# Per-block output store, and reordering of the expert-weight transposes and their waits on the tensor engine before the FFN output projection

A Trainium2 kernel in raw Bass, reviewed for correctness before it was run.

## The reference

~~~python
import numpy as np
import jax
import jax.numpy as jnp
def _softmax(x, axis=-1):
    return jax.nn.softmax(x, axis=axis)
def _gelu(x):
    return jax.nn.gelu(x, approximate=True)
def _silu(x):
    return jax.nn.silu(x)
def _sigmoid(x):
    return jax.nn.sigmoid(x)
def _layernorm(x, axis=-1, eps=1e-05):
    m = jnp.mean(x, axis=axis, keepdims=True)
    v = jnp.var(x, axis=axis, keepdims=True)
    return (x - m) / jnp.sqrt(v + eps)
def _scatter_add(tgt, idx, src, axis=0):
    return tgt.at[idx].add(src)
def _segment_sum(src, seg, n):
    return jax.ops.segment_sum(src, seg, n)
kernel_name = 'mk_gnn_ffn_d1_gnn_r32_15f210'
def setup_inputs(seed: int=0):
    np.random.seed(seed)
    _w = jnp.asarray
    def _rec_inputs():
        import jax
        import jax.numpy as jnp
        _gk = jax.random.key(seed)
        x = -0.0001538 + 1 * jax.random.normal(jax.random.fold_in(_gk, 1), (256, 768), jnp.float32)
        src = jax.random.randint(jax.random.fold_in(_gk, 2), (8192,), 0, 256, jnp.int32)
        dst = jax.random.randint(jax.random.fold_in(_gk, 3), (8192,), 0, 256, jnp.int32)
        _o = jnp.argsort(dst, stable=True)
        src = src[_o]
        dst = dst[_o]
        return (x, src, dst)
    x, src, dst = _rec_inputs()
    def _L0_gnn_setup():
        import jax, jax.numpy as jnp
        import numpy as np
        NEG_SLOPE = 0.2
        EPS = 1e-16
        N_NODES = 256
        N_EDGES = 2048
        D_IN = 768
        D_HID = 768
        H1 = 8
        H2 = 1
        def gat_layer(x, W, a_s, a_d, b, edge_index, concat):
            n = x.shape[0]
            H, C = a_s.shape
            h = (x @ W).reshape(n, H, C)
            src, dst = (edge_index[0], edge_index[1])
            alpha_s = jnp.einsum('nhc,hc->nh', h, a_s)
            alpha_d = jnp.einsum('nhc,hc->nh', h, a_d)
            e = jax.nn.leaky_relu(alpha_s[src] + alpha_d[dst], NEG_SLOPE)
            m = jax.ops.segment_max(e, dst, num_segments=n)
            e = jnp.exp(e - m[dst])
            denom = jax.ops.segment_sum(e, dst, num_segments=n)
            alpha = e / (denom[dst] + EPS)
            msg = h[src] * alpha[:, :, None]
            out = jax.ops.segment_sum(msg, dst, num_segments=n)
            out = out.reshape(n, H * C) if concat else out.mean(axis=1)
            return out + b
        key = jax.random.key(seed)
        ks = jax.random.split(key, 10)
        x = jax.random.normal(ks[0], (N_NODES, D_IN), dtype=jnp.float32)
        edge_list = jax.random.randint(ks[1], (2, N_EDGES), 0, N_NODES, dtype=jnp.int32)
        s = 0.05
        W1 = jax.random.normal(ks[2], (D_IN, H1 * D_HID), dtype=jnp.float32) * s
        a_src1 = jax.random.normal(ks[3], (H1, D_HID), dtype=jnp.float32) * s
        a_dst1 = jax.random.normal(ks[4], (H1, D_HID), dtype=jnp.float32) * s
        b1 = jnp.zeros((H1 * D_HID,), dtype=jnp.float32)
        W2 = jax.random.normal(ks[5], (H1 * D_HID, H2 * D_HID), dtype=jnp.float32) * s
        a_src2 = jax.random.normal(ks[6], (H2, D_HID), dtype=jnp.float32) * s
        a_dst2 = jax.random.normal(ks[7], (H2, D_HID), dtype=jnp.float32) * s
        b2 = jnp.zeros((H2 * D_HID,), dtype=jnp.float32)
        return {'x': x, 'W1': W1, 'a_src1': a_src1, 'a_dst1': a_dst1, 'b1': b1, 'W2': W2, 'a_src2': a_src2, 'a_dst2': a_dst2, 'b2': b2, 'edge_list': edge_list}
    _L0_gnn_all = _L0_gnn_setup()
    _L0_gnn_in = {k: v for k, v in _L0_gnn_all.items() if k in ('W1', 'a_src1', 'a_dst1', 'b1', 'W2', 'a_src2', 'a_dst2', 'b2')}
    del _L0_gnn_all
    def _L0_ffn_setup():
        import jax, jax.numpy as jnp
        import numpy as np
        B, S, D, F = (2, 512, 768, 96)
        L, H, DK = (4, 12, 64)
        E, K = (8, 2)
        NB, MAXD = (32, 128)
        MOE_LAYERS = (1, 3)
        EPS = 1e-06
        def t5_layer_norm(x, w):
            var = jnp.mean(x * x, axis=-1, keepdims=True)
            return w * x * jax.lax.rsqrt(var + EPS)
        def relative_position_bias(rel_emb, seq_len):
            ctx = jnp.arange(seq_len)[:, None]
            mem = jnp.arange(seq_len)[None, :]
            rel = mem - ctx
            nb = NB // 2
            buckets = (rel > 0).astype(jnp.int32) * nb
            n = jnp.abs(rel)
            max_exact = nb // 2
            is_small = n < max_exact
            nf = jnp.maximum(n, 1).astype(jnp.float32)
            large = max_exact + (jnp.log(nf / max_exact) / np.log(MAXD / max_exact) * (nb - max_exact)).astype(jnp.int32)
            large = jnp.minimum(large, nb - 1)
            buckets = buckets + jnp.where(is_small, n, large)
            return rel_emb[buckets].transpose(2, 0, 1)[None]
        def moe_ffn(x2d, gw, w1, w2):
            logits = x2d @ gw
            vals, idx = jax.lax.top_k(logits, K)
            gsc = jax.nn.softmax(vals, axis=-1)
            T = x2d.shape[0]
            cw = jnp.zeros((T, E), x2d.dtype).at[jnp.arange(T)[:, None], idx].add(gsc)
            def body(acc, xs):
                w1e, w2e, cwe = xs
                y = jax.nn.gelu(x2d @ w1e, approximate=False) @ w2e
                return (acc + cwe[:, None] * y, None)
            out, _ = jax.lax.scan(body, jnp.zeros_like(x2d), (w1, w2, cw.T))
            return out
        key = jax.random.key(seed)
        ks = list(jax.random.split(key, 16))
        def nrm(k, shape, scale=0.02):
            return jax.random.normal(k, shape, jnp.float32) * scale
        M = len(MOE_LAYERS)
        return {'x': nrm(ks[0], (B, S, D), 1.0), 'attn_q': nrm(ks[1], (L, D, H * DK)), 'attn_k': nrm(ks[2], (L, D, H * DK)), 'attn_v': nrm(ks[3], (L, D, H * DK)), 'attn_o': nrm(ks[4], (L, H * DK, D)), 'ffn_wi': nrm(ks[5], (L, D, F)), 'ffn_wo': nrm(ks[6], (L, F, D)), 'ln1': jnp.ones((L, D), jnp.float32), 'ln2': jnp.ones((L, D), jnp.float32), 'ln_f': jnp.ones((D,), jnp.float32), 'rel_emb': nrm(ks[7], (NB, H), 0.1), 'gate_w': nrm(ks[8], (M, D, E)), 'moe_w1': nrm(ks[9], (M, E, D, F)), 'moe_w2': nrm(ks[10], (M, E, F, D))}
    _L0_ffn_all = _L0_ffn_setup()
    _L0_ffn_in = {k: v for k, v in _L0_ffn_all.items() if k in ('attn_q', 'attn_k', 'attn_v', 'attn_o', 'ffn_wi', 'ffn_wo', 'ln1', 'ln2', 'ln_f', 'rel_emb', 'gate_w', 'moe_w1', 'moe_w2')}
    del _L0_ffn_all
    return {'x': x, 'src': src, 'dst': dst, 'L0_gnn_W1': _L0_gnn_in['W1'], 'L0_gnn_a_src1': _L0_gnn_in['a_src1'], 'L0_gnn_a_dst1': _L0_gnn_in['a_dst1'], 'L0_gnn_b1': _L0_gnn_in['b1'], 'L0_gnn_W2': _L0_gnn_in['W2'], 'L0_gnn_a_src2': _L0_gnn_in['a_src2'], 'L0_gnn_a_dst2': _L0_gnn_in['a_dst2'], 'L0_gnn_b2': _L0_gnn_in['b2'], 'L0_ffn_attn_q': _L0_ffn_in['attn_q'], 'L0_ffn_attn_k': _L0_ffn_in['attn_k'], 'L0_ffn_attn_v': _L0_ffn_in['attn_v'], 'L0_ffn_attn_o': _L0_ffn_in['attn_o'], 'L0_ffn_ffn_wi': _L0_ffn_in['ffn_wi'], 'L0_ffn_ffn_wo': _L0_ffn_in['ffn_wo'], 'L0_ffn_ln1': _L0_ffn_in['ln1'], 'L0_ffn_ln2': _L0_ffn_in['ln2'], 'L0_ffn_ln_f': _L0_ffn_in['ln_f'], 'L0_ffn_rel_emb': _L0_ffn_in['rel_emb'], 'L0_ffn_gate_w': _L0_ffn_in['gate_w'], 'L0_ffn_moe_w1': _L0_ffn_in['moe_w1'], 'L0_ffn_moe_w2': _L0_ffn_in['moe_w2']}
def reference(x, src, dst, L0_gnn_W1, L0_gnn_a_src1, L0_gnn_a_dst1, L0_gnn_b1, L0_gnn_W2, L0_gnn_a_src2, L0_gnn_a_dst2, L0_gnn_b2, L0_ffn_attn_q, L0_ffn_attn_k, L0_ffn_attn_v, L0_ffn_attn_o, L0_ffn_ffn_wi, L0_ffn_ffn_wo, L0_ffn_ln1, L0_ffn_ln2, L0_ffn_ln_f, L0_ffn_rel_emb, L0_ffn_gate_w, L0_ffn_moe_w1, L0_ffn_moe_w2):
    import jax
    import jax.numpy as jnp
    def _L0_gnn_ref(x, W1, a_src1, a_dst1, b1, W2, a_src2, a_dst2, b2, edge_list):
        import jax, jax.numpy as jnp
        import numpy as np
        NEG_SLOPE = 0.2
        EPS = 1e-16
        N_NODES = 256
        N_EDGES = 2048
        D_IN = 768
        D_HID = 768
        H1 = 8
        H2 = 1
        def gat_layer(x, W, a_s, a_d, b, edge_index, concat):
            n = x.shape[0]
            H, C = a_s.shape
            h = (x @ W).reshape(n, H, C)
            src, dst = (edge_index[0], edge_index[1])
            alpha_s = jnp.einsum('nhc,hc->nh', h, a_s)
            alpha_d = jnp.einsum('nhc,hc->nh', h, a_d)
            e = jax.nn.leaky_relu(alpha_s[src] + alpha_d[dst], NEG_SLOPE)
            m = jax.ops.segment_max(e, dst, num_segments=n)
            e = jnp.exp(e - m[dst])
            denom = jax.ops.segment_sum(e, dst, num_segments=n)
            alpha = e / (denom[dst] + EPS)
            msg = h[src] * alpha[:, :, None]
            out = jax.ops.segment_sum(msg, dst, num_segments=n)
            out = out.reshape(n, H * C) if concat else out.mean(axis=1)
            return out + b
        h = gat_layer(x, W1, a_src1, a_dst1, b1, edge_list, concat=True)
        h = jax.nn.elu(h)
        out = gat_layer(h, W2, a_src2, a_dst2, b2, edge_list, concat=True)
        return out
    def _L0_ffn_ref(x, attn_q, attn_k, attn_v, attn_o, ffn_wi, ffn_wo, ln1, ln2, ln_f, rel_emb, gate_w, moe_w1, moe_w2):
        import jax, jax.numpy as jnp
        import numpy as np
        B, S, D, F = (2, 512, 768, 96)
        L, H, DK = (4, 12, 64)
        E, K = (8, 2)
        NB, MAXD = (32, 128)
        MOE_LAYERS = (1, 3)
        EPS = 1e-06
        def t5_layer_norm(x, w):
            var = jnp.mean(x * x, axis=-1, keepdims=True)
            return w * x * jax.lax.rsqrt(var + EPS)
        def relative_position_bias(rel_emb, seq_len):
            ctx = jnp.arange(seq_len)[:, None]
            mem = jnp.arange(seq_len)[None, :]
            rel = mem - ctx
            nb = NB // 2
            buckets = (rel > 0).astype(jnp.int32) * nb
            n = jnp.abs(rel)
            max_exact = nb // 2
            is_small = n < max_exact
            nf = jnp.maximum(n, 1).astype(jnp.float32)
            large = max_exact + (jnp.log(nf / max_exact) / np.log(MAXD / max_exact) * (nb - max_exact)).astype(jnp.int32)
            large = jnp.minimum(large, nb - 1)
            buckets = buckets + jnp.where(is_small, n, large)
            return rel_emb[buckets].transpose(2, 0, 1)[None]
        def moe_ffn(x2d, gw, w1, w2):
            logits = x2d @ gw
            vals, idx = jax.lax.top_k(logits, K)
            gsc = jax.nn.softmax(vals, axis=-1)
            T = x2d.shape[0]
            cw = jnp.zeros((T, E), x2d.dtype).at[jnp.arange(T)[:, None], idx].add(gsc)
            def body(acc, xs):
                w1e, w2e, cwe = xs
                y = jax.nn.gelu(x2d @ w1e, approximate=False) @ w2e
                return (acc + cwe[:, None] * y, None)
            out, _ = jax.lax.scan(body, jnp.zeros_like(x2d), (w1, w2, cw.T))
            return out
        b, s, d = x.shape
        bias = relative_position_bias(rel_emb, s)
        h = x
        mi = 0
        for i in range(L):
            nx = t5_layer_norm(h, ln1[i])
            q = (nx @ attn_q[i]).reshape(b, s, H, DK)
            k = (nx @ attn_k[i]).reshape(b, s, H, DK)
            v = (nx @ attn_v[i]).reshape(b, s, H, DK)
            scores = jnp.einsum('bqhd,bkhd->bhqk', q, k) + bias
            attn = jax.nn.softmax(scores, axis=-1)
            ctx = jnp.einsum('bhqk,bkhd->bqhd', attn, v).reshape(b, s, H * DK)
            h = h + ctx @ attn_o[i]
            nx = t5_layer_norm(h, ln2[i])
            y = jax.nn.relu(nx @ ffn_wi[i]) @ ffn_wo[i]
            if i in MOE_LAYERS:
                y = y + moe_ffn(nx.reshape(-1, d), gate_w[mi], moe_w1[mi], moe_w2[mi]).reshape(b, s, d)
                mi += 1
            h = h + y
        return t5_layer_norm(h, ln_f)
    edge_index = jnp.stack([src, dst])
    x = x + _L0_gnn_ref(_layernorm(x, axis=-1), L0_gnn_W1, L0_gnn_a_src1, L0_gnn_a_dst1, L0_gnn_b1, L0_gnn_W2, L0_gnn_a_src2, L0_gnn_a_dst2, L0_gnn_b2, edge_index)
    x = x + _L0_ffn_ref(_layernorm(x, axis=-1)[None], L0_ffn_attn_q, L0_ffn_attn_k, L0_ffn_attn_v, L0_ffn_attn_o, L0_ffn_ffn_wi, L0_ffn_ffn_wo, L0_ffn_ln1, L0_ffn_ln2, L0_ffn_ln_f, L0_ffn_rel_emb, L0_ffn_gate_w, L0_ffn_moe_w1, L0_ffn_moe_w2)[0]
    return x
_drawn_inputs = setup_inputs
def setup_inputs(seed=0):
    import zlib
    import numpy as np
    out = dict(_drawn_inputs(seed))
    spreads = {'L0_gnn_b1': (0.0, 0.1),
     'L0_gnn_b2': (0.0, 0.1),
     'L0_ffn_ln1': (1.0, 0.2),
     'L0_ffn_ln2': (1.0, 0.6),
     'L0_ffn_ln_f': (1.0, 0.2)}
    factors = {'L0_ffn_rel_emb': 8.0, 'L0_ffn_gate_w': 2.716}
    for name, (base, spread) in spreads.items():
        noise = np.random.default_rng([zlib.crc32(name.encode()), seed]).standard_normal(out[name].shape)
        drawn = base * np.exp(spread * noise) if base else spread * noise
        out[name] = jnp.asarray(drawn.astype(out[name].dtype))
    for name, factor in factors.items():
        out[name] = (out[name] * factor).astype(out[name].dtype)
    return out
~~~

## The kernel before

This version passed the check below.

Parts that the change does not touch are left out, as marked.

~~~python
from contextlib import ExitStack, contextmanager
import numpy as np
import concourse.bass as bass
from concourse import mybir
F32 = mybir.dt.float32
F32R = mybir.dt.float32r
BF16 = mybir.dt.bfloat16
I32 = mybir.dt.int32
ALU = mybir.AluOpType
ACT = mybir.ActivationFunctionType
AX = mybir.AxisListType.X
P = 128
N = 256
NB = N // P
D = 768
KC = D // P
HALF = D // 2
SLAB = KC * HALF
E = 8192
EC = E // P
GH = 8
L = 4
H = 12
DK = 64
F = 96
NE = 8
NBUCKET = 32
RING = 4
GNN_SLABS = 4 * GH
PAIR_SLABS = 24
SLABS = GNN_SLABS + L // 2 * PAIR_SLABS + 2
REL = 2 * N - 1
BW = REL - P + 1
MASKED = -1e30
BIG = 3e38
FIRST_POS = (0, 10)
WI_POS = (8, 18)
WO_POS = (9, 23)
WI_WIDTH = (F, F + NE)
W1_POS, W2_POS = 19, 21
AHEAD = 2
POOL_SPLITS = ((7, 10, 11), (17, 20, 21, 22, 24, 25))
LAST_BANKS = (6, 4, 5)
EXPERT_BANK = (2, 1, 3, 0, 1, 2)
PB = 4
# ... lines 46 to 60 left out
def build(nc, x, src, dst, slabs, avec, a2, b1c, b2, ln1c, ln2c, lnf, rel, ident_in,
          iota_in, buckets_in, earlier_in, out):
    with ExitStack() as ctx:
        def sb(name, shape, dt=F32):
            return ctx.enter_context(nc.sbuf_tensor(name, shape, dt))
        def sem(name):
            return ctx.enter_context(nc.semaphore(name))
# ... lines 68 to 87 left out
        with ExitStack() as gctx:
            def gsb(name, shape, dt=F32):
                return gctx.enter_context(nc.sbuf_tensor(name, shape, dt))
# ... lines 91 to 131 left out
        rms_row = sb("rms_row", [P, N])
        final = v_nat
        ssq4 = sb("ssq4", [P, NB, 2])
        ssq = sb("ssq", [P, NB])
# ... lines 136 to 149 left out
        bank = [ctx.enter_context(nc.psum_tensor(f"bank{b}", [P, 512], F32)) for b in range(8)]
        dist_dram = nc.dram_tensor("dist_dram", (P, H, REL), F32, kind="Internal").ap()
# ... lines 152 to 158 left out
        bias_loaded = sem("bias_loaded")
        out_stored = sem("out_stored")
        pool_const = sem("pool_const")
        rs_ready = sem("rs_ready")
# ... lines 163 to 165 left out
        slab_used = sem("slab_used")
        nx_ready = sem("nx_ready")
        res_ready = sem("res_ready")
        sq_ready = sem("sq_ready")
        nxT_full = sem("nxT_full")
        spread_ready = sem("spread_ready")
        row2_full = sem("row2_full")
        rms_row_ready = sem("rms_row_ready")
        act_hi_ready = sem("act_hi_ready")
        act_lo_ready = sem("act_lo_ready")
        vec_ready = sem("vec_ready")
        onehot_ready = sem("onehot_ready")
        onehot_used = sem("onehot_used")
        count_full = sem("count_full")
        count_ready = sem("count_ready")
        mask_ready = sem("mask_ready")
        dist_full = sem("dist_full")
        dist_ready = sem("dist_ready")
        h_part = sem("h_part")
        h_ready = sem("h_ready")
        alpha_ready = sem("alpha_ready")
        row_ready = sem("row_ready")
        row_full = sem("row_full")
        gmax_ready = sem("gmax_ready")
        gexp_ready = sem("gexp_ready")
        gp_ready = sem("gp_ready")
        gpT_full = sem("gpT_full")
        gpT_ready = sem("gpT_ready")
        agg_full = sem("agg_full")
        y_ready = sem("y_ready")
        elu_min_ready = sem("elu_min_ready")
        elu_exp_ready = sem("elu_exp_ready")
        elu_ready = sem("elu_ready")
        hid_hi_ready = sem("hid_hi_ready")
        hid_lo_ready = sem("hid_lo_ready")
        agg2_full = sem("agg2_full")
        qk_part = sem("qk_part")
        qk_ready = sem("qk_ready")
        v_part = sem("v_part")
        v_ready = sem("v_ready")
        s_full = sem("s_full")
        max_ready = sem("max_ready")
        exp_ready = sem("exp_ready")
        p_ready = sem("p_ready")
        pT_full = sem("pT_full")
        pT_ready = sem("pT_ready")
        ctx_full = sem("ctx_full")
        ctx_hi_ready = sem("ctx_hi_ready")
        ctx_lo_ready = sem("ctx_lo_ready")
        o_part = sem("o_part")
        base_ready = sem("base_ready")
        base_hi_ready = sem("base_hi_ready")
        base_lo_ready = sem("base_lo_ready")
        logitT_ready = sem("logitT_ready")
        logit_full = sem("logit_full")
        lmax_ready = sem("lmax_ready")
        gexp2_ready = sem("gexp2_ready")
        cw_ready = sem("cw_ready")
        cwx_ready = sem("cwx_ready")
        cwT_full = sem("cwT_full")
        m_part = sem("m_part")
        scaled_ready = sem("scaled_ready")
        gelu_ready = sem("gelu_ready")
        weighted_ready = sem("weighted_ready")
        m_hi_ready = sem("m_hi_ready")
        m_lo_ready = sem("m_lo_ready")
        out_part = sem("out_part")
        final_ready = sem("final_ready")
        dve_step = sem("dve_step")
        xv = x.rearrange("(b p) d -> p b d", p=P)
        ov = out.rearrange("(b p) d -> p b d", p=P)
        def slab_shape(pos):
            if pos in WI_POS:
                return P, KC * WI_WIDTH[WI_POS.index(pos)]
            if pos in WO_POS:
                return F, D
            return P, SLAB
        def halves(b):
            return bank[b][:, :].rearrange("p (c n) -> p c n", c=2)
        def turned(c):
            return halves(4 + 2 * (c // 3) + (c % 3 + 1) // 2)[:, (c % 3 + 1) % 2, :]
        def cols(half):
            return slice(half * HALF, (half + 1) * HALF)
        def pair_round(it, pos):
            return it * (PAIR_SLABS // RING) + (GNN_SLABS // RING + pos // RING + 1)
        def pair_slab(it, pos):
            return it * PAIR_SLABS + (GNN_SLABS + pos)
        block = ctx.enter_context(nc.Block())
        @block.sync
        def _(sp):
            sp.dma_start(res[:, 0, :], xv[:, 0, :]).then_inc(x_loaded, 16)
            sp.dma_start(res[:, 1, :], xv[:, 1, :]).then_inc(x1_loaded, 16)
            sp.dma_start(ident[:, :], ident_in).then_inc(x1_loaded, 16)
            for r in range(RING):
                sp.dma_start(raw[:, r, :], slabs[r]).then_inc(raw_loaded[r], 16)
            with sp.Fori(1, GH) as k:
                for r in range(RING):
                    sp.wait_ge(lo_ready[r], k)
                    sp.dma_start(raw[:, r, :], slabs[k * 4 + r]).then_inc(raw_loaded[r], 16)
            def load_pos(it, pos):
                rows, n = slab_shape(pos)
                r = pos % RING
                sp.wait_ge(lo_ready[r], pair_round(it, pos) - 1)
                sp.dma_start(raw[0:rows, r, 0:n], slabs[pair_slab(it, pos), 0:rows, 0:n])\
                    .then_inc(raw_loaded[r], 16)
            for pos in range(AHEAD):
                load_pos(0, pos)
            with sp.Fori(0, L // 2) as it:
                for pos in range(AHEAD, PAIR_SLABS + AHEAD):
                    load_pos(it, pos)
            sp.wait_ge(final_ready, 2)
            sp.dma_start(ov, final[:, :, :]).then_inc(out_stored, 16)
            sp.wait_ge(out_stored, 16)
        @block.gpsimd
        def _(pool):
            pool.dma_start(idx_i[:, 0, :], src.rearrange("(p c) -> p c", p=P)).then_inc(idx_loaded, 16)
            pool.dma_start(idx_i[:, 1, :], dst.rearrange("(p c) -> p c", p=P)).then_inc(idx_loaded, 16)
            pool.dma_start(iota[:, :], iota_in.partition_broadcast(P)).then_inc(idx_loaded, 16)
            nc.gpsimd.memset(zeros[:, :], 0.0).then_inc(pool_const, 1)
            nc.gpsimd.memset(minus_half[:, :], -0.5).then_inc(pool_const, 1)
            pool.wait_ge(pool_const, 2)
            def power(n):
                pool.wait_ge(rs_ready, n)
                nc.gpsimd.tensor_tensor(rs_out[:, :], rs_in[:, :], minus_half[:, :], ALU.pow)\
                    .then_inc(rstd_ready, 1)
            def head_vectors(i, source):
                pool.dma_start(av[:, :, :], source.partition_broadcast(P)).then_inc(av_loaded, 16)
            def split(r, hi, rows=P, n=SLAB):
                pool.wait_ge(hi_ready, hi)
                nc.gpsimd.tensor_tensor(w_lo[0:rows, r, 0:n], raw[0:rows, r, 0:n],
                                        w_hi[0:rows, r, 0:n].bitcast(F32), ALU.subtract)\
                    .then_inc(lo_ready[r], 1)
            def split_pos(it, pos):
                split(pos % RING, pair_slab(it, pos + 1), *slab_shape(pos))
            power(1)
            head_vectors(0, avec[0])
            for slab in range(1, RING):
                split(slab, slab + 1)
            pool.wait_ge(alpha_ready, 1)
            head_vectors(1, avec[1])
            pool.wait_ge(dist_ready, 1)
            pool.dma_start(dist_dram.rearrange("p h r -> h p r"),
                           dist[:, :].unsqueeze(1).to_broadcast([H, P, REL])).then_inc(dist_stored, 16)
            for r in range(2):
                split(r, RING + r + 1)
            with pool.Fori(2, GH) as i:
                pool.wait_ge(alpha_ready, i)
                head_vectors(i, avec[i])
                split(3, i * 4)
            pool.wait_ge(alpha_ready, GH)
            head_vectors(GH, a2)
            split(3, GH * 4)
            power(2)
            pool.wait_ge(agg2_full, 4)
            pool.wait_ge(dist_stored, 16)
            skew = bass.AP(tensor=dist_dram.tensor, offset=dist_dram.offset + P - 1,
                           ap=[[H * REL - 1, P], [REL, H], [1, BW]])
            pool.dma_start(bias[:, :, :], skew).then_inc(bias_loaded, 16)
            pool.dma_start(lnf_sb[:, :], lnf.partition_broadcast(P)).then_inc(bias_loaded, 16)
            power(3)
            with pool.Fori(0, L // 2) as it:
                for par in range(2):
                    for pos in POOL_SPLITS[par][:2]:
                        split_pos(it, pos)
                    power(it * 4 + (2 * par + 4))
                    for pos in POOL_SPLITS[par][2:]:
                        split_pos(it, pos)
                    power(it * 4 + (2 * par + 5))
        @block.scalar
        def _(act):
            for t, s_ in ((b1_sb, b1c), (ln1_sb, ln1c), (ln2_sb, ln2c),
                          (rel_sb, rel), (buckets, buckets_in)):
                act.dma_start(t[:, :], s_).then_inc(small_loaded, 16)
            act.dma_start(b2_sb[:, :], b2.partition_broadcast(P)).then_inc(small_loaded, 16)
            act.dma_start(earlier[:, :, :], earlier_in.partition_broadcast(P)).then_inc(small_loaded, 16)
            def split(k, r, rows=P, n=SLAB, first=False):
                act.wait_ge(raw_loaded[r], 16 * (k + 1))
                if not first:
                    act.wait_ge(slab_used, k * 4 + (r - 3))
                nc.scalar.activation(w_hi[0:rows, r, 0:n], raw[0:rows, r, 0:n], ACT.Copy)\
                    .then_inc(hi_ready, 1)
            def split_pos(it, pos):
                split(it * (PAIR_SLABS // 4) + (GNN_SLABS // 4 + pos // 4), pos % 4, *slab_shape(pos))
            def act_high(m, half, weight=None):
                for c in range(3 * half, 3 * half + 3):
                    if c % 3 < 2:
                        act.wait_ge(nxT_full, m * 4 + (2 * half + c % 3 + 1))
                    if weight is None:
                        ins = nc.scalar.activation(act_hi[:, c, :], turned(c), ACT.Copy)
                    else:
                        ins = nc.scalar.activation(act_hi[:, c, :], turned(c), ACT.Copy, scale=weight(c))
                    ins.then_inc(act_hi_ready, 1)
            def h_copy(i, g, slab, buf, b):
                half, tok = divmod(g, 2)
                if tok == 0:
                    act.wait_ge(h_part, i * 2 + (half + 1))
                else:
                    act.wait_ge(slab_used, slab + (half + 1))
                nc.scalar.activation(h_nat[:, buf, tok, cols(half)], bank[b][:, 0:HALF], ACT.Copy)\
                    .then_inc(h_ready, 1)
            def row_spread(i):
                act.wait_ge(alpha_ready, i + 1)
                nc.scalar.activation(srcrow[:, :, :],
                                     alpha[:, 0, :].unsqueeze(2).to_broadcast([P, NB, P]),
                                     ACT.Copy).then_inc(row_ready, 1)
            def graph_exp(i):
                act.wait_ge(gmax_ready, i + 1)
                for b in range(NB):
                    nc.scalar.activation(z_sb[:, b, :], e_sb[:, b, :], ACT.Exp, scale=-1.0,
                                         bias=gmax[:, b:b + 1]).then_inc(gexp_ready, 1)
            def graph_pT(i):
                act.wait_ge(gpT_full, i + 1)
                nc.scalar.activation(gpT[:, :, :], halves(7), ACT.Copy).then_inc(gpT_ready, 1)
            def elu_bias(i, p, banks=(6, 7, 6)):
                act.wait_ge(agg_full, i * 3 + (p + 1))
                if p == 2:
                    act.wait_ge(elu_ready, i * 3 + 1)
                for c in range(2):
                    col = i * KC + (2 * p + c)
                    nc.scalar.activation(elu_y[:, p % 2, c, :], halves(banks[p])[:, c, :], ACT.Identity,
                                         bias=b1_sb[:, bass.ds(col, 1)]).then_inc(y_ready, 1)
            def elu_exp(i, p):
                act.wait_ge(elu_min_ready, i * 3 + (p + 1))
# ... lines 389 to 496 left out
            with act.Fori(0, L // 2) as it:
                for par in range(2):
# ... lines 499 to 517 left out
                    for hd in range(H):
                        probT_copy(ly, hd)
                        if hd + 2 < H:
                            scores_exp(ly, hd + 2)
                        if hd % 2 == 0 and hd >= 2:
                            context_high(ly, hd // 2 - 1)
                    context_high(ly, H // 2 - 1)
# ... lines 525 to 546 left out
                    for b in range(NB):
                        nc.scalar.activation(cwx[:, b, :].rearrange("p (e f) -> p e f", e=NE),
                                             cw[:, b, :].unsqueeze(2).to_broadcast([P, NE, F]),
                                             ACT.Copy).then_inc(cwx_ready, 1)
                    def expert_gelu(f):
                        act.wait_ge(scaled_ready, it * KC + (f + 1))
# ... lines 553 to 571 left out
        def _(dve):
# ... lines 573 to 621 left out
            def graph_max(i):
                dve.wait_ge(row_full, i + 1)
                dve.wait_ge(alpha_ready, i + 1)
                if not (isinstance(i, int) and i == 0):
                    dve.wait_ge(gpT_full, i)
                for b in range(NB):
# ... lines 628 to 825 left out
            with own.loop(0, L // 2, 2 * dense + 11) as it:
                for par in range(2):
# ... lines 828 to 848 left out
                    for hd in range(H):
                        scores_norm(ly, hd)
                        if hd + 3 < H:
                            scores_max(ly, hd + 3)
                        if hd % 2 == 1 and hd >= 3:
                            context_low(ly, (hd - 3) // 2)
                    context_low(ly, H // 2 - 1)
# ... lines 856 to 863 left out
                    if par == 0:
                        dve.wait_ge(base_hi_ready, ly + 1)
                        nc.vector.scalar_tensor_tensor(hid_lo[0:F, KC, :], bank[0][0:F, 0:N], 0.0,
                                                       hid_hi[0:F, KC, :].bitcast(F32), ALU.max, ALU.subtract)\
                            .then_inc(base_lo_ready, 1)
                        add_blocks(m + 2, ln1(ly + 1),
                                   [(out_part, it * 5 + 1), (out_part, it * 5 + 2), (out_part, it * 5 + 3),
# ... lines 871 to 877 left out
                    nc.vector.tensor_tensor(hid_lo[0:F, KC, :], base[0:F, :],
                                            hid_hi[0:F, KC, :].bitcast(F32), ALU.subtract)\
                        .then_inc(base_lo_ready, 1)
                    def expert_scaled(f):
                        if f % 3 < 2:
# ... lines 883 to 898 left out
                    for f in range(KC):
                        dve.wait_ge(cwT_full, it * 3 + (f // 2 + 1))
                        dve.wait_ge(gelu_ready, it * KC + (f + 1))
                        if f >= 2:
# ... lines 903 to 916 left out
            for b in range(NB):
                own.link(nc.vector.scalar_tensor_tensor(final[:, b, :], res[:, b, :], rs_out[:, b:b + 1],
                                                        lnf_sb[:, :], ALU.mult, ALU.mult))
                nc.vector.tensor_tensor(final[:, b, :], final[:, b, :], x1[:, b, :], ALU.add)\
                    .then_inc(final_ready, 1)
        @block.tensor
        def _(pe):
# ... lines 924 to 929 left out
            def by_tokens(g, r, a_hi, a_lo, to, start=True, stop=True, ready=None, chunks=range(KC)):
                tok = slice(g % 2 * P, (g % 2 + 1) * P)
                for c in chunks:
                    if ready is not None:
                        ready(c)
                    last = split3(to, a_hi[:, c, tok], a_lo[:, c, tok],
                                  part(w_hi, r, c, 0, HALF), part(w_lo, r, c, 0, HALF),
                                  start and c == 0, stop and c == KC - 1)
                return last
            def by_features(to, r, a, b, width=HALF, ready=None, chunks=range(KC)):
# ... lines 940 to 955 left out
            def features(i, rnd, r, after_first=None, after_third=None, groups=range(4), ready=None):
                for g in groups:
                    half, tok = divmod(g, 2)
                    if tok == 0:
                        pe.wait_ge(lo_ready[r + half], rnd)
                    if g >= 2 or not (isinstance(i, int) and i == 0):
                        pe.wait_ge(h_ready, i * 4 + (g - 1))
                    last = by_tokens(g, r + half, act_hi, act_lo, bank[4 + g % 2][:, 0:HALF],
                                     ready=ready if g == 0 else None)
                    last.then_inc(slab_used if tok else h_part, 1)
                    if g == 0 and after_first is not None:
                        after_first()
                    if g == 2 and after_third is not None:
                        after_third()
            def source_row(i, wait_y=True):
                pe.wait_ge(row_ready, i + 1)
                if not wait_y:
                    pe.wait_ge(gpT_ready, i)
                elif not (isinstance(i, int) and i == 0):
                    pe.wait_ge(y_ready, i * 6 - 2)
                for b in range(NB):
# ... lines 977 to 985 left out
            def aggregate(i, buf, banks=(6, 7, 6)):
                pe.wait_ge(gpT_ready, i + 1)
                for p in range(3):
                    if p == 2 and banks[2] == 6:
                        pe.wait_ge(y_ready, i * 6 + 2)
                    if isinstance(i, int) and i == GH - 1:
                        pe.wait_ge(y_ready, i * 6 + (2 * p - 4))
                    for c in range(2):
# ... lines 994 to 998 left out
            def second_features(i, rnd, r, last_head=False, between=None, hi=hid_hi, lo=hid_lo):
                for g in range(4):
# ... lines 1001 to 1008 left out
                    elif last_head:
                        last.then_inc(h_part, 1)
                    if g == 1 and between is not None:
                        between()
            pe.wait_ge(pool_const, 1)
# ... lines 1014 to 1093 left out
                pe.wait_ge(spread_ready, value)
                for b in range(NB):
                    last = nc.tensor.transpose(bank[3][:, b * P:(b + 1) * P], spread[:, b, :], ident[:, :])
                last.then_inc(row2_full, 1)
            turn_tokens(1, 0)
            with pe.Fori(0, L // 2) as it:
                for par in range(2):
                    ly = it * 2 + par
                    p0 = FIRST_POS[par]
                    m = it * 4 + (2 * par + 1)
                    early, late = range(0, 3), range(3, KC)
                    def low_part(pos):
                        pe.wait_ge(lo_ready[pos % RING], pair_round(it, pos))
                    low = lambda m_: lambda k: pe.wait_ge(act_lo_ready, m_ * KC + (k + 1))
                    low_part(p0)
                    r = p0 % RING
                    by_features(bank[0][:, 0:N], r, 0, P, ready=low(m), chunks=early)
                    turn_tokens(m, 1)
                    for n in (1, 2):
                        by_features(bank[n][:, 0:N], r, n * P, (n + 1) * P, chunks=early)
                    for n in range(3):
                        last = by_features(bank[n][:, 0:N], r, n * P, (n + 1) * P, chunks=late,
                                           ready=low(m) if n == 0 else None)
                        last.then_inc(slab_used if n == 2 else qk_part, 1)
                        if n == 0:
                            row_of_rms(it * 3 + (par + 1))
                    for n in range(3, 12):
                        half, c = divmod(n, 3)
                        if c == 0:
                            low_part(p0 + half)
                        if n == 3:
                            pe.wait_ge(rms_row_ready, it * 3 + (par + 1))
                        else:
                            pe.wait_ge(qk_ready, ly * 12 + (n - 3))
                        last = by_features(bank[n % 4][:, 0:N], (p0 + half) % RING, c * P, (c + 1) * P)
                        last.then_inc(slab_used if c == 2 else qk_part, 1)
                    for g in range(4):
                        half, tok = divmod(g, 2)
                        if tok == 0:
                            low_part(p0 + 4 + half)
                        if g == 3:
                            pe.wait_ge(qk_ready, ly * 12 + 12)
                            for hd in range(4):
                                scores(ly, hd)
                        last = by_tokens(g, (p0 + 4 + half) % RING, act_hi, act_lo, bank[4 + g][:, 0:HALF])
                        last.then_inc(slab_used if tok else v_part, 1)
                    pe.wait_ge(v_ready, ly * 4 + 2)
                    def first_of_o(c):
                        pe.wait_ge(ctx_lo_ready, ly * KC + (c + 1))
                        return by_tokens(0, (p0 + 6) % RING, hid_hi, hid_lo, bank[0][:, 0:HALF],
                                         chunks=range(c, c + 1))
                    for j in range(H // 2):
                        for hd in (2 * j, 2 * j + 1):
                            if hd == H - 3:
                                low_part(p0 + 6)
                                pe.wait_ge(max_ready, ly * H + 9)
                            if hd >= H - 3:
                                first_of_o(hd - (H - 3))
                            turn_probs(ly, hd)
                            if hd + 4 < H:
                                scores(ly, hd + 4)
                        if j == H // 2 - 1:
                            first_of_o(3)
                        if j == 0:
                            pe.wait_ge(v_ready, ly * 4 + 4)
                        context(ly, j)
                    for c in range(4, KC):
                        last = first_of_o(c)
                    last.then_inc(o_part, 1)
                    for g in range(1, 4):
                        half, tok = divmod(g, 2)
                        if g == 2:
                            low_part(p0 + 7)
                        if g == 3:
                            turn_tokens(m + 1, 0)
                        last = by_tokens(g, (p0 + 6 + half) % RING, hid_hi, hid_lo, bank[g][:, 0:HALF])
                        last.then_inc(slab_used if tok else o_part, 1)
                    low_part(WI_POS[par])
                    wi = WI_POS[par] % RING
                    width = WI_WIDTH[par]
                    by_features(bank[0][0:width, 0:N], wi, 0, width, width=width, ready=low(m + 1), chunks=early)
                    turn_tokens(m + 1, 1)
                    if par == 1:
                        low_part(W1_POS)
                        for f in range(2):
                            by_features(bank[EXPERT_BANK[f]][:, 0:N], W1_POS % RING, f * P, (f + 1) * P, chunks=early)
                    by_features(bank[0][0:width, 0:N], wi, 0, width, width=width, ready=low(m + 1), chunks=late)\
                        .then_inc(slab_used, 1)
                    if par == 1:
                        row_of_rms(it * 3 + 3)
                        for f in range(KC):
                            half, c = divmod(f, 3)
                            if f == 1:
                                pe.wait_ge(logitT_ready, it + 1)
                            if f == 2:
                                pe.wait_ge(rms_row_ready, it * 3 + 3)
                            if f == 3:
                                low_part(W1_POS + 1)
                                pe.wait_ge(base_ready, it + 1)
                            if f >= 4:
                                pe.wait_ge(scaled_ready, it * KC + 2)
                            last = by_features(bank[EXPERT_BANK[f]][:, 0:N], (W1_POS + half) % RING, c * P, (c + 1) * P,
                                               chunks=late if f < 2 else range(KC))
                            last.then_inc(slab_used if c == 2 else m_part, 1)
                            if f == 1:
                                for b in range(NB):
                                    last = nc.tensor.transpose(bank[6][:, b * NE:(b + 1) * NE],
                                                               logitT[F:F + NE, b * P:(b + 1) * P],
                                                               ident[F:F + NE, F:F + NE])
                                last.then_inc(logit_full, 1)
                            if f == 3:
                                pe.wait_ge(cwx_ready, it * 2 + 2)
                                for k in range(KC):
                                    for b in range(NB):
                                        last = nc.tensor.transpose(
                                            halves(4 + k // 2)[:, k % 2, b * P:(b + 1) * P],
                                            cwx[:, b, k * P:(k + 1) * P], ident[:, :])
                                    if k % 2 == 1:
                                        last.then_inc(cwT_full, 1)
                    pe.wait_ge(base_lo_ready, ly + 1)
                    low_part(WO_POS[par])
                    if par == 1:
                        pe.wait_ge(scaled_ready, it * KC + 5)
                    wo = WO_POS[par] % RING
                    def base_out(g):
                        half, tok = divmod(g, 2)
                        ts = slice(tok * P, (tok + 1) * P)
                        return split3(bank[g][:, 0:HALF], hid_hi[0:F, KC, ts], hid_lo[0:F, KC, ts],
                                      w_hi[0:F, wo, cols(half)], w_lo[0:F, wo, cols(half)], True, par == 0)
                    if par == 0:
                        for g in range(4):
                            if g == 3:
                                turn_tokens(m + 2, 0)
                            base_out(g).then_inc(slab_used if g == 3 else out_part, 1)
                    else:
                        base_out(0)
                        base_out(1)
                        low_part(W2_POS)
                        for c in range(KC):
                            pe.wait_ge(m_lo_ready, it * KC + (c + 1))
                            for g in range(2):
                                last = by_tokens(g, W2_POS % RING, hid_hi, hid_lo, bank[g][:, 0:HALF],
                                                 start=False, chunks=range(c, c + 1))
                                if c == KC - 1:
                                    last.then_inc(slab_used if g else out_part, 1)
                        pe.wait_ge(scaled_ready, it * KC + KC)
                        base_out(2)
                        low_part(W2_POS + 1)
                        by_tokens(2, (W2_POS + 1) % RING, hid_hi, hid_lo, bank[2][:, 0:HALF], start=False)\
                            .then_inc(out_part, 1)
                        turn_tokens(m + 2, 0)
                        base_out(3)
                        by_tokens(3, (W2_POS + 1) % RING, hid_hi, hid_lo, bank[3][:, 0:HALF], start=False)\
                            .then_inc(slab_used, 2)
def kernel(x, src, dst, **w):
    import concourse.bacc as bacc
    from concourse.bass_utils import run_bass_kernel_spmd
    def columns(t, k=KC):
        t = np.asarray(t)
        return t.reshape(k, P, 2, t.shape[1] // 2).transpose(2, 1, 0, 3).reshape(2, P, -1)
    def g(name):
        return np.asarray(w[name])
    slabs = np.zeros((SLABS, P, SLAB), np.float32)
    at = 0
    def put(t):
        nonlocal at
        slabs[at:at + len(t), :t.shape[1], :t.shape[2]] = t
        at += len(t)
    W1, W2 = g("L0_gnn_W1"), g("L0_gnn_W2")
    put(columns(W1[:, :D]))
    put(columns(W1[:, D:2 * D]))
    for i in range(GH):
        if i + 2 < GH:
            put(columns(W1[:, (i + 2) * D:(i + 3) * D]))
        put(columns(W2[i * D:(i + 1) * D]))
    for ly in range(L):
        for name in "qkvo":
            put(columns(g("L0_ffn_attn_" + name)[ly]))
        wi = g("L0_ffn_ffn_wi")[ly]
        if ly % 2:
            wi = np.concatenate([wi, g("L0_ffn_gate_w")[ly // 2]], axis=1)
        put(wi.reshape(KC, P, -1).transpose(1, 0, 2).reshape(1, P, -1))
        if ly % 2:
            m = ly // 2
            put(columns(g("L0_ffn_moe_w1")[m].transpose(1, 0, 2).reshape(D, NE * F)))
            put(columns(g("L0_ffn_moe_w2")[m].reshape(NE * F, D)))
        put(g("L0_ffn_ffn_wo")[ly][None])
    far = np.abs(np.arange(-(N - 1), N))
    starts = list(range(1, 8)) + [int(np.ceil(8 * 2 ** (k / 2))) for k in range(8)]
    bucket = sum((far >= s).astype(np.int64) for s in starts) + 16 * (np.arange(-(N - 1), N) > 0)
    buckets = (np.arange(NBUCKET)[:, None] == bucket[None]).astype(np.float32)
    arrays = {
        "x": np.asarray(x), "src": np.asarray(src), "dst": np.asarray(dst), "slabs": slabs,
        "avec": np.stack([g("L0_gnn_a_src1"), g("L0_gnn_a_dst1")], axis=1),
        "a2": np.concatenate([g("L0_gnn_a_src2"), g("L0_gnn_a_dst2")]),
        "b1c": g("L0_gnn_b1").reshape(GH * KC, P).T,
        "b2": g("L0_gnn_b2"),
        "ln1c": np.concatenate([g("L0_ffn_ln1").reshape(-1), g("L0_ffn_ln_f")]).reshape(-1, P).T,
        "ln2c": g("L0_ffn_ln2").reshape(L * KC, P).T,
        "lnf": g("L0_ffn_ln_f"),
        "rel": g("L0_ffn_rel_emb"),
        "ident": np.eye(P, dtype=np.float32),
        "iota": np.arange(N, dtype=np.float32),
        "buckets": buckets,
        "earlier": np.tril(np.ones((NE, NE), np.float32), -1),
    }
    nc = bacc.Bacc("TRN2", target_bir_lowering=False, num_devices=1)
    ins, args = {}, []
    for name, a in arrays.items():
        a = np.ascontiguousarray(a)
        ins[f"in_{name}"] = a
        args.append(nc.dram_tensor(f"in_{name}", a.shape, mybir.dt.from_np(a.dtype),
                                   kind="ExternalInput").ap())
    out = nc.dram_tensor("out", (N, D), F32, kind="ExternalOutput").ap()
    build(nc, *args, out)
    return run_bass_kernel_spmd(nc, [ins], core_ids=[0]).results[0]["out"]
~~~

## The change

The change shortens the tail of the kernel by storing each 128-token block of the result as soon as its final add completes. On the tensor engine it moves the combine-weight transposes behind expert feature group 4 and runs them block by block, so the first block starts after one `cwx_ready` increment. It also drops a tensor-engine wait on `base_lo_ready` ahead of the output projection, relying on the waits on `lo_ready` and `scaled_ready` that follow.

~~~diff
--- before.py
+++ after.py
@@ -272,11 +272,12 @@
                 load_pos(0, pos)
             with sp.Fori(0, L // 2) as it:
                 for pos in range(AHEAD, PAIR_SLABS + AHEAD):
                     load_pos(it, pos)
-            sp.wait_ge(final_ready, 2)
-            sp.dma_start(ov, final[:, :, :]).then_inc(out_stored, 16)
-            sp.wait_ge(out_stored, 16)
+            for b in range(NB):
+                sp.wait_ge(final_ready, b + 1)
+                sp.dma_start(ov[:, b, :], final[:, b, :]).then_inc(out_stored, 16)
+            sp.wait_ge(out_stored, NB * 16)
         @block.gpsimd
         def _(pool):
             pool.dma_start(idx_i[:, 0, :], src.rearrange("(p c) -> p c", p=P)).then_inc(idx_loaded, 16)
             pool.dma_start(idx_i[:, 1, :], dst.rearrange("(p c) -> p c", p=P)).then_inc(idx_loaded, 16)
@@ -1200,18 +1201,17 @@
                                     last = nc.tensor.transpose(bank[6][:, b * NE:(b + 1) * NE],
                                                                logitT[F:F + NE, b * P:(b + 1) * P],
                                                                ident[F:F + NE, F:F + NE])
                                 last.then_inc(logit_full, 1)
-                            if f == 3:
-                                pe.wait_ge(cwx_ready, it * 2 + 2)
-                                for k in range(KC):
-                                    for b in range(NB):
+                            if f == 4:
+                                for b in range(NB):
+                                    pe.wait_ge(cwx_ready, it * 2 + (b + 1))
+                                    for k in range(KC):
                                         last = nc.tensor.transpose(
                                             halves(4 + k // 2)[:, k % 2, b * P:(b + 1) * P],
                                             cwx[:, b, k * P:(k + 1) * P], ident[:, :])
-                                    if k % 2 == 1:
-                                        last.then_inc(cwT_full, 1)
-                    pe.wait_ge(base_lo_ready, ly + 1)
+                                        if b == NB - 1 and k % 2 == 1:
+                                            last.then_inc(cwT_full, 1)
                     low_part(WO_POS[par])
                     if par == 1:
                         pe.wait_ge(scaled_ready, it * KC + 5)
                     wo = WO_POS[par] % RING
~~~

## The check

The check is the build for the chip, then a run in the instruction-level simulator with its race detector on. The run must end, and the outputs must be finite and agree with the reference within bounds. The ways it can end:

A. it passes
B. a data race: two accesses to the same memory (SBUF, PSUM or DRAM) that nothing orders, a PSUM bank conflict among them
C. a semaphore race: a wait that different increments can meet, or an increment or clear that is not ordered with a wait and can change what the wait sees
D. deadlock or hang: instructions wait on each other for ever, whether the build finds the cycle, the simulator stops, or the run times out
E. NaN or inf turns up in an output or on the way
F. wrong values: finite, but they differ from the reference by more than the check allows
G. a read of memory that was never written or still holds another tile's data, or an access out of bounds
H. the build refuses the kernel: no space, an operand or instruction that the hardware rules do not allow, or a check of the builder such as low-precision accumulation
I. the chip stops the program with an error

## The review, before the run

**Output store.** The vector engine increments `final_ready` once per block, in order. The sync engine waits for `b + 1` and reads only `final[:, b, :]`, while the vector engine may still be writing the other block. Both DMAs share `out_stored`, but the only wait is for `NB * 16` = 32, the full total, so no intermediate value is trusted. This is safe.

**Transposes: counts.** ACT increments `cwx_ready` once per block, two per trip. The new waits are `it*2 + 1` and `it*2 + 2`. `cwT_full` is incremented only for `b == NB - 1` and odd `k`, three per trip. At that point both blocks of chunks `k-1` and `k` are written. The vector wait `it * 3 + (f // 2 + 1)` still matches.

**Transposes: banks.** They write banks 4, 5 and 6, while groups 4 and 5 use banks 1 and 2. Bank 6 held the logits. The shown ACT loop over `cwx` has no wait per block, so the gate wait precedes both blocks, and all logits are consumed before even the first increment. Each transpose overwrites its own columns, so the new order does not change the data.

**Transposes: possible cycle.** Group 4 now waits for `scaled_ready >= it*KC + 2` before `cwT_full` is produced. That would hang only if the vector engine held one of its first two scalings behind `cwT_full`. The visible vector loop waits on `cwT_full` together with `gelu_ready`, which itself follows scaling, so this is unlikely.

**Removed wait, par = 1.** `pe.wait_ge(scaled_ready, it * KC + 5)` remains. On the vector engine the expert scalings come after the subtraction that writes `hid_lo[0:F, KC, :]`, and that subtraction reads the finished `hid_hi`. Five scalings therefore imply the base halves are complete. Bank 0, used by group 3, has also been drained. This trip is covered.

**Removed wait, par = 0.** This place deserves the least trust. The deleted line stood outside the `if par == 1` block, so it served both layers of each pair. With par = 0 the tensor engine now runs this sequence:

- the late `by_features(bank[0][0:width, 0:N], ...)`, which increments `slab_used`;
- `low_part(9)`, a wait on `lo_ready[1]`;
- `base_out(0)`, which reads `hid_hi[0:F, KC, ts]` and `hid_lo[0:F, KC, ts]` and writes `bank[0][:, 0:HALF]`.

The producer of `hid_lo` is the vector `scalar_tensor_tensor(hid_lo[0:F, KC, :], bank[0][0:F, 0:N], 0.0, hid_hi..., ALU.max, ALU.subtract)`. It runs after `base_hi_ready` and signals only `base_lo_ready`. It also reads bank 0 itself.

The question is whether `lo_ready[1]` for position 9 can stand in for that signal. `POOL_SPLITS[0]` is `(7, 10, 11)`, so position 9 is not split on GpSimd, which leaves the vector engine. The vector engine goes directly from the base subtraction to `add_blocks(m + 2, ...)`, whose first listed wait is `out_part` = `it * 5 + 1`. That increment comes from `base_out(0)`, which itself needs position 9. The split must therefore precede the base subtraction in vector order, or the previous version would have hung. So `lo_ready[1]` does not imply `base_lo_ready`.

In layers 0 and 2, nothing orders three pairs:

- the vector write of `hid_lo[0:F, KC, :]` against the matmul read;
- the vector read of bank 0 against the new matmul write of bank 0, same bank and same quadrants, which the Trainium skill's PSUM page describes as a collision that hardware does not arbitrate;
- very probably the ACT write of `hid_hi[0:F, KC, :]` and its bank 0 read.

The projection can also start on stale or, in the first trip, unwritten base activations. NaN or wrong values are therefore secondary ways to fail, but the race detector should name the unordered access.

**Numerics and shapes.** On the tensor engine no operand shape, dtype or accumulation flag changes.

Chances: A 4%, B 76%, C 2%, D 3%, E 5%, F 4%, G 5%, H 0.5%, I 0.5%.

Forecast: B.

## The result

The version read memory that it had not written, or went out of bounds.

~~~text
RuntimeError: Attempt to read data for sbuf tensor hid_hi (id: 11) accessed memory that's uninitialized
~~~

## The repair

A later version passed the same check. Against the failing version:

~~~diff
--- before.py
+++ after.py
@@ -1205,18 +1205,19 @@
                             if f == 4:
                                 for b in range(NB):
                                     pe.wait_ge(cwx_ready, it * 2 + (b + 1))
                                     for k in range(KC):
                                         last = nc.tensor.transpose(
                                             halves(4 + k // 2)[:, k % 2, b * P:(b + 1) * P],
                                             cwx[:, b, k * P:(k + 1) * P], ident[:, :])
                                         if b == NB - 1 and k % 2 == 1:
                                             last.then_inc(cwT_full, 1)
+                    pe.wait_ge(base_lo_ready, ly + 1)
                     low_part(WO_POS[par])
                     if par == 1:
                         pe.wait_ge(scaled_ready, it * KC + 5)
                     wo = WO_POS[par] % RING
                     def base_out(g):
                         half, tok = divmod(g, 2)
                         ts = slice(tok * P, (tok + 1) * P)
                         return split3(bank[g][:, 0:HALF], hid_hi[0:F, KC, ts], hid_lo[0:F, KC, ts],
                                       w_hi[0:F, wo, cols(half)], w_lo[0:F, wo, cols(half)], True, par == 0)
~~~

## Why

**The fault.** The change deleted `pe.wait_ge(base_lo_ready, ly + 1)`. That line stood after the `if par == 1` block, at the level of the `par` loop, so it served both layers of a pair. The moved transposes and their waits belong to the odd layer only.

**Order of events in layer 0** (`it = 0`, `par = 0`, `ly = 0`):

1. The tensor engine finishes the late `by_features(bank[0][0:width, 0:N], ...)` and increments `slab_used`.
2. The first-layer activations are then made from bank 0. The high part goes to `hid_hi[0:F, KC, :]`, and `base_hi_ready` announces it. The vector engine waits for that signal, reads bank 0 and `hid_hi`, writes `hid_lo[0:F, KC, :]` and increments `base_lo_ready`.
3. With the wait gone, the tensor engine does not stay for step 2. Its next wait is `low_part(WO_POS[par])`, that is `low_part(9)`: `lo_ready[1]` at least `pair_round(0, 9)` = 8 + 2 + 1 = 11.
4. It then runs `base_out(0)`, which reads `hid_hi[0:F, KC, ts]` and `hid_lo[0:F, KC, ts]`.

The wait in step 3 concerns weights, not activations. The ACT split of position 9 has k = 8 + 2 = 10 and r = 1, so it asks for `slab_used` of 10 * 4 - 2 = 38. That count is reached when slab 37, position 5, has been used. Position 5 is the second half of the V projection, far earlier in the layer. The low part of the weights must also precede the vector engine's base subtraction, as the review argued from the cycle it would otherwise make. So `lo_ready[1]` can reach 11 while step 2 is still to come.

In layer 0 nothing has filled chunk `KC` of `hid_hi`, and the simulator refuses the read: "accessed memory that's uninitialized". In layer 2 the same gap would give layer 1's values instead. The message therefore belongs to layer 0.

**The repair.** It puts back the single line `pe.wait_ge(base_lo_ready, ly + 1)` before `low_part(WO_POS[par])`. The vector engine increments `base_lo_ready` once per layer, so `ly + 1` is the right count. In even layers the increment follows `dve.wait_ge(base_hi_ready, ly + 1)`, so there this one wait covers `hid_hi`, `hid_lo` and the reads of bank 0 behind both. It is a cure, since it orders the reads after the writes; nothing is prefilled to quiet the check.

The other parts of the change are innocent. The per-block store and the transposes under `f == 4` stay as they were in the version that passes.

**Not settled.** Which matmul inside `split3` made the read, and whether the race detector would have reported the missing order had the read not stopped the run, is not shown. For `par == 1`, the review's argument that `scaled_ready` at `it * KC + 5` already implies `base_lo_ready` is plausible. A wait restored for even layers only was not run.

## On a chip

It could do harm: the code leaves nothing to hold `base_out(0)` back until the activations are written, so the matmul can take whatever SBUF holds in layer 0, and layer 1's activations in layer 2. `base_out(0)` can also write bank 0 while other engines still read it, which the Trainium skill's "PSUM — Partial Sum Buffer" page describes as a collision that the hardware does not arbitrate, with wrong data for the readers and an error status. This rests on the code and that page; no chip run is shown.

## The review in hindsight

The review found the cause: the deleted wait served both layers, `lo_ready[1]` cannot stand in for it, and `base_out(0)` in layer 0 may run too soon. It chose B, however, and the run ended as G, to which it gave 5%.

The step that went wrong is "NaN or wrong values are therefore secondary ways to fail, but the race detector should name the unordered access." Just before it, the review had written that the first trip could read "unwritten base activations". It did not follow that up with the simulator's refusal of reads of unwritten memory, and assumed without checking that the race report would come first.

The visible code gave G more weight than 5%. The tensor engine reaches `base_out(0)` straight after its own group, with the weights' ACT split waiting only for the slab's load and for `slab_used` 38, while the producer must still read bank 0 and write chunk `KC`. On the first trip the likely order is therefore read before first write. The review listed `hid_hi` last, with "very probably"; the ACT lines that write it are not printed, and it is the tensor the tool named.

## What to carry to other kernels

When a wait is removed because a neighbouring wait seems to imply it, check that claim for every branch and trip that reaches the line; a wait outside an `if` may be the only guard of the other branch. A semaphore that says weights are ready need say nothing of the activations they multiply. When ordering is lost, ask what the buffer holds on the first trip: if it has never been written, the simulator may stop at the read with an uninitialized-memory error before any race is reported.
